# A change to a kernel

A Trainium2 kernel in raw Bass. Each change is traced through the code before it is run; then its result is given, and at the end why.

## The inputs

From the reference program:

~~~python
kernel_name = 'mk_pixart_resid_d2_seqx_r2_3b6e33'
~~~

The reference program's inputs, by name, type and shape:

~~~text
x: float32 [4, 2048, 512]
ctx_1024: float32 [4, 77, 512]
condB_tau: float32 [4]
fside_BxS2_0: float32 [4, 77]
L0_xcond_Wq: float32 [512, 512]
L0_xcond_bq: float32 [512]
L0_xcond_Wk: float32 [512, 512]
L0_xcond_bk: float32 [512]
L0_xcond_Wv: float32 [512, 512]
L0_xcond_bv: float32 [512]
L0_xcond_Wo: float32 [512, 512]
L0_xcond_bo: float32 [512]
L0_ffn_Win: float32 [512, 64]
L0_ffn_bin_: float32 [64]
L0_ffn_W1: float32 [64, 16]
L0_ffn_b1: float32 [64, 16]
L0_ffn_W2: float32 [64, 16]
L0_ffn_b2: float32 [64]
L0_ffn_Wout: float32 [64, 512]
L0_ffn_bout: float32 [512]
L1_xcond_Wq: float32 [512, 512]
L1_xcond_bq: float32 [512]
L1_xcond_Wk: float32 [512, 512]
L1_xcond_bk: float32 [512]
L1_xcond_Wv: float32 [512, 512]
L1_xcond_bv: float32 [512]
L1_xcond_Wo: float32 [512, 512]
L1_xcond_bo: float32 [512]
L1_ffn_ln_w: float32 [512]
L1_ffn_ln_b: float32 [512]
L1_ffn_Wqkv: float32 [1536, 512]
L1_ffn_Wout_l: float32 [512, 512]
L1_ffn_rt_q: float32 [1, 512]
L1_ffn_rt_kv: float32 [1, 512]
L1_ffn_gamma: float32 [512]
L1_ffn_Wq: float32 [512, 512]
L1_ffn_Wkv: float32 [1024, 512]
L1_ffn_Wout_h: float32 [512, 512]
L1_ffn_null_kv: float32 [2, 8, 64]
L1_ffn_null_q: float32 [512]
~~~

## The kernel

This version passes the check below. Parts that the changes do not touch are left out, as marked.

~~~python
import math
from contextlib import ExitStack
import concourse.bass as bass
from concourse import mybir
ALU = mybir.AluOpType
ACT = mybir.ActivationFunctionType
X = mybir.AxisListType.X
F = mybir.dt.float32
I32 = mybir.dt.int32
R = mybir.dt.float32r
B, S, D = 4, 2048, 512
NK = 77
NQ, NKV = 256, 512
NT = B * S // 128
NB = NT // 4
# ... lines 16 to 26 left out
    def wait_ge(self, sem, v):
        if v <= 0:
            return
        v += self.base.get(sem.name, 0)
        if v > self.top.get(sem.name, 0):
            self.top[sem.name] = v
            self.eng.wait_ge(sem, v)
class Banks:
    def __init__(self, pool):
        self.pool, self.turn, self.at, self.item = list(pool), 0, {}, {}
    def take(self, item):
        bank = self.pool[self.turn % len(self.pool)]
        self.turn += 1
        before = self.item.get(bank)
        self.item[bank], self.at[item] = item, bank
        return bank, before
# ... lines 43 to 48 left out
def again(*ended):
    for sem, v in ended:
        Once.base[sem.name] = v
    return [sem for sem, v in ended]
# ... lines 53 to 58 left out
PREP = (0, 2, 4, 6, 8, 10, 12, 15, 17, 19, 21)
LATE = (12, 13, 14, 15, 16, 17, 18, 19, 20, 21, 22)
FEED = (0, 2, 4, 6, 8, 10, 12, 14, 15, 16, 17, 18, 19, 20, 21, 22, 23)
def slot_a(z, prep, feed, kv, setkv, loadx, loadx19, new_q, new_o, raws, wbias):
    p, s = divmod(z, 24)
    if p == 0 and s < 8:
        setkv(1, s)
# ... lines 66 to 78 left out
    if p < 31:
        if (p + 1) % 4 == 0 and s in (0, 3):
            kv((p + 1) // 4, s // 3)
        at = LATE if p in (15, 16, 17) else PREP
        if s in at:
            prep(p + 1, at.index(s))
    f, s = divmod(z - 33, 24)
    if 0 <= f < NB and s in FEED:
        feed(f, FEED.index(s))
def walk_a(scores=nothing, softexp=nothing, ptrans=nothing, pv=nothing, otrans=nothing, wo=nothing, route=nothing,
           prep=nothing, feed=nothing, kv=nothing, setkv=nothing, loadx=nothing, loadx19=nothing, new_q=nothing,
           new_o=nothing, raws=nothing, wbias=nothing):
    side = (prep, feed, kv, setkv, loadx, loadx19, new_q, new_o, raws, wbias)
    kv(0, 0)
    kv(0, 1)
    for k in range(11):
        prep(0, k)
    for n in range(2 * NT + 3):
        cur, p1, p2 = n < 2 * NT, 1 <= n <= 2 * NT, 2 <= n < 2 * NT + 2
        if n - 3 >= NT:
            route(n - 3)
        if cur:
            scores(n, 0)
            scores(n, 1)
        if p2:
            otrans(n - 2)
        if p1:
            ptrans(n - 1, 0)
        if cur:
            scores(n, 2)
        if p1:
            ptrans(n - 1, 1)
        if cur:
            scores(n, 3)
        slot_a(6 * n, *side)
        if p1:
            ptrans(n - 1, 2)
        slot_a(6 * n + 1, *side)
        if p1:
            ptrans(n - 1, 3)
        if p2:
            wo(n - 2)
        slot_a(6 * n + 2, *side)
        if p1:
            pv(n - 1, 0)
        slot_a(6 * n + 3, *side)
        if p1:
            pv(n - 1, 1)
        if cur:
            softexp(n)
        slot_a(6 * n + 4, *side)
        slot_a(6 * n + 5, *side)
def slot_b(z, prep, gath):
    p, s = divmod(z, 16)
    if p + 1 < NB:
# ... lines 134 to 136 left out
    if z >= 4 * (NT - 3):
        gath(0, z - 4 * (NT - 3))
def walk_b(prep=nothing, wl=nothing, scores=nothing, softexp=nothing, ptrans=nothing, pv=nothing, otrans=nothing,
           wo=nothing, loadxy=nothing, rt=nothing, gath=nothing, loadh=nothing):
# ... lines 141 to 149 left out
    for n in range(NT + 2):
        cur, p1, p2 = n < NT, 1 <= n <= NT, n >= 2
        z = 4 * (n + 1)
        if n == NT - 4:
            loadh()
        if cur:
            loadxy(n)
            scores(n, 0)
        if p2:
            otrans(n - 2)
        rt(6 * n)
        if cur:
            scores(n, 1)
# ... lines 163 to 171 left out
        if p2:
            wo(n - 2, 0)
        if p1:
            ptrans(n - 1, 3)
        if p2:
            wo(n - 2, 1)
        slot_b(z + 1, prep, gath)
        rt(6 * n + 3)
        if p1:
            pv(n - 1, 0)
        slot_b(z + 2, prep, gath)
        rt(6 * n + 4)
        if p1:
            pv(n - 1, 1)
# ... lines 186 to 189 left out
def slot_c(z, gath, prep):
    b, s = divmod(z, 32)
# ... lines 192 to 198 left out
def walk_c(split=nothing, gath=nothing, prep=nothing, scores=nothing, trans=nothing, pv=nothing, wout=nothing):
# ... lines 200 to 206 left out
    for m in range(69):
        if m < 64:
            scores(m)
# ... lines 210 to 213 left out
        if 3 <= m < 67:
            pv(m - 3)
        if 4 <= m < 68 and (m - 4) % 8 == 7:
            wout((m - 4) // 8)
def build(nc, a, out):
    PE, V, A, G, SY = nc.tensor, nc.vector, nc.scalar, nc.gpsimd, nc.sync
    Once.base.clear()
    pe, ve, ac, gp, sy = (Once(e) for e in (PE, V, A, G, SY))
    with ExitStack() as top:
        def sems(names):
            return [top.enter_context(nc.semaphore(s)) for s in names.split()]
        def dram(name, shape):
            return nc.dram_tensor(name, shape, F, kind="Internal").ap()
# ... lines 227 to 232 left out
        X3d = dram("x3_scratch", (B * S, D))
        X2d = dram("x2_scratch", (B * S, D))
        Yd = dram("y_scratch", (B * S, D))
        Vd = dram("v_scratch", (2, B, 16, NK, 33))
        cumd = dram("cum_scratch", (8, S))
        fd = dram("f_scratch", (2 * B * S, 1))
        stage_end, = sems("stage_end")
        def barrier(n):
            for e, w in ((PE, pe), (V, ve), (A, ac), (G, gp), (SY, sy)):
                e.drain().then_inc(stage_end, 1)
                w.wait_ge(stage_end, 5 * n)
        def mms(outp, pairs):
            for i, (l, r) in enumerate(pairs):
                m = PE.matmul(outp, l, r, start=(i == 0), stop=(i == len(pairs) - 1))
            return m
        def mms3(outp, parts, first=True, final=True):
            for i, (lh, ll, rh, rl) in enumerate(parts):
                PE.matmul(outp, lh, rh, start=(first and i == 0), stop=False)
                PE.matmul(outp, lh, rl, start=False, stop=False)
                m = PE.matmul(outp, ll, rh, start=False, stop=(final and i == len(parts) - 1))
            return m
        def turn4(bank, src):
            for c in range(4):
                m = PE.transpose(ps[:, bank, 128 * c:128 * c + 128], src[:, 128 * c:128 * c + 128], ident[:, :])
            return m
        def quad(bank):
            return ps[:, bank, :].rearrange("p (c n) -> p c n", c=4)
        sb = alloc(top)
        ps = top.enter_context(nc.psum_tensor("ps", [128, 8, 512], F))
# ... lines 262 to 264 left out
        scol = sb("scol", [128, 2, NT])
        mvx = sb("mvx", [128, NT, 2])
        rsx = sb("rsx", [128, NT])
        comb = sb("comb", [128, NT])
# ... lines 269 to 276 left out
        at = arena("arena_x", 8192)
        xT = [at(f"xT{i}", 4096 * i, [128, 2, 4, D], R) for i in (0, 1)]
        raw = at("raw", 0, [128, 4, 3 * D])
        QU, Sw = at("QU", 0, [128, 2, 4, D]), at("Sw", 4096, [128, 2, 2048])
        hi = [at("Wkv0", 0, [128, 4, 2 * D], R), at("Wh0", 4096, [128, 4, D], R), at("Who0", 6144, [128, 4, D], R)]
        ld_ident, ld_raw, ld_cb = sems("ld_ident ld_raw ld_cb")
        v_chain, = sems("v_chain")
        vc = Chain(v_chain)
        pa = ExitStack()
        sb = alloc(pa)
        st, mv = sb("st", [128, 2, 4, 6]), sb("mv", [128, 2, 4, 2])
        vepsl, nm_, rs = sb("vepsl", [128, 2, 4]), sb("nm_", [128, 2, 4]), sb("rs", [128, 2, 4])
        Wq = [sb(f"Wq{i}", [128, 4, D], R) for i in (0, 1)]
        Wo = [sb(f"Wo{i}", [128, 4, D], R) for i in (0, 1)]
        Win = [sb(f"Win{i}", [128, 4, 128], R) for i in (0, 1)]
        OTp = [sb(f"OTp{i}", [128, 2, 4, 128], R) for i in (0, 1)]
        bq = sb("bq", [128, 2, 4])
# ... lines 294 to 300 stand in the diff
        dlt = sb("dlt", [128, B, NK])
        XB = sb("XB", [128, 4, 4, D])
        QT = sb("QT", [128, 2, 4, D])
        Sb = sb("Sb", [128, 2, 16 * NK])
        PT = sb("PT", [103, 12, 128])
        mx = sb("mx", [128, 2, 16])
        sTa = sb("sTa", [128, 3 * D])
        sT, junk, acc = (sTa[:, i * D:i * D + D] for i in (0, 1, 2))
        stage = sb("vstage", [NK, 16, 33])
# ... lines 310 to 312 left out
        vx, nmx = sb("vx", [128, NT]), sb("nmx", [128, NT])
        kc = sb("kc", [128, 16])
        tau = kc[:, 12:16]
        ctxT = sTa[:, 0:4 * B * NK].rearrange("p (k n) -> p k n", k=4)
        b2t = sTa[0:64, 4 * B * NK:4 * B * NK + 128]
        wk, wv = XB[:, 2, :, :], XB[:, 3, :, :]
        win4 = zx[:, :].rearrange("p (k m) -> p k m", k=4)
        xin = a["x"].rearrange("(n t p) d -> n p t d", t=4, p=128)
        X2 = X2d.rearrange("(n t p) d -> n p t d", t=4, p=128)
        ld_ctx, ld_small, ld_wk, ld_wv, ld_wq, ld_wo, ld_win = sems("ld_ctx ld_small ld_wk ld_wv ld_wq ld_wo ld_win")
        ld_x = sems("ld_x0 ld_x1 ld_x2 ld_x3")
        ld_VB = sems("ld_VB0 ld_VB1")
        st_V, = sems("st_V")
        st_x2 = sems("st_x20 st_x21")
        st_x3 = sems("st_x30 st_x31 st_x32 st_x33")
        pe_kv, pe_bias, pe_q, pe_s, pe_pt, pe_pv, pe_ot, pe_wo, pe_win, pe_wout = sems(
            "pe_kv pe_bias pe_q pe_s pe_pt pe_pv pe_ot pe_wo pe_win pe_wout")
        pe_xt = sems("pe_xt0 pe_xt1")
        v_init, v_kv, v_feed, v_wlo, v_kb = sems("v_init v_kv v_feed v_wlo v_kb")
        v_eps, v_xlo = sems("v_eps0 v_eps1"), sems("v_xlo0 v_xlo1")
        v_sadd, v_max, v_on, v_olo, v_x, v_vx, v_sc, v_comb, v_acc, v_xf, v_bl = sems(
            "v_sadd v_max v_on v_olo v_x v_vx v_sc v_comb v_acc v_xf v_bl")
        a_whi, a_q, a_exp, a_pt, a_ohi, a_st, a_relu, a_zx = sems("a_whi a_q a_exp a_pt a_ohi a_st a_relu a_zx")
        a_ln, a_xhi = sems("a_ln0 a_ln1"), sems("a_xhi0 a_xhi1")
        g_chain, g_sub, g_rx, g_cf = sems("g_chain g_sub g_rx g_cf")
# ... lines 338 to 344 stand in the diff
                 "xT": lambda s, u, t: (v_xlo[s], 4 * u + t + 1),
                 "Q": lambda u, c: (a_q, 4 * u + c + 1),
                 "win": lambda u: (a_st, u + 1),
                 "wout": lambda u, t: (v_xf, 4 * u + t + 1),
                 "S": lambda n, g: (v_sadd, 4 * n + g + 1),
                 "PT": lambda n, g: (a_pt, 4 * n + g + 1),
                 "PV": lambda n, f: (v_on, 2 * n + f + 1),
                 "OT": lambda n: (v_olo, n + 1),
                 "Wo": lambda n: (v_x, n + 1),
# ... lines 354 to 365 stand in the diff
            return XB[:, ring(u) % 4, :, :]
        def x_loaded(u):
            return ld_x[ring(u) % 4], 16 * (ring(u) // 4 + 1)
        def batch(n):
            return n % NT // 16
        def kvi(n):
            return n // 16
        def tensor_a():
            def setkv(L, k):
                if k < 4:
                    p = take("K", L, k)
                    pe.wait_ge(ld_wk, 16 * (L + 1))
                    pe.wait_ge(ld_ctx, 64)
                    mms(ps[:, p, 0:B * NK], [(wk[:, i, 128 * k:128 * k + 128], ctxT[:, i, :])
                                             for i in range(4)]).then_inc(pe_kv, 1)
                else:
                    p = take("V", L, k - 4)
                    pe.wait_ge(ld_wv, 16 * (L + 1))
                    o = NK * (k - 4)
                    mms(ps[0:NK, p, :], [(ctxT[:, i, o:o + NK], wv[:, i, :]) for i in range(4)]).then_inc(pe_kv, 1)
            def turn(s, u, t):
                p = take("xT", s, u, t)
# ... lines 388 to 390 left out
            def prep(u, k):
                if 3 <= k < 7:
                    turn(0, u, k - 3)
                elif k >= 7:
                    c = k - 7
                    p = take("Q", u, c)
                    pe.wait_ge(v_xlo[0], 4 * u + 4)
                    pe.wait_ge(v_wlo, WQ[u // NB])
                    q = slice(128 * c, 128 * c + 128)
                    mms3(ps[:, p, :], [(Wq[0][:, i, q], Wq[1][:, i, q], xT[0][:, 0, i, :], xT[1][:, 0, i, :])
                                       for i in range(4)]).then_inc(pe_q, 1)
            def feed(u, k):
                if 3 <= k < 7:
                    turn(1, u, k - 3)
                elif k == 7:
                    p = take("win", u)
                    pe.wait_ge(v_xlo[1], 4 * u + 4)
                    pe.wait_ge(v_wlo, WIN)
                    mms3(ps[:, p, :], [(Win[0][:, i, :], Win[1][:, i, :], xT[0][:, 1, i, :], xT[1][:, 1, i, :])
                                       for i in range(4)]).then_inc(pe_win, 1)
                elif k >= 13:
                    t = k - 13
                    p = take("wout", u, t)
                    pe.wait_ge(v_acc, 8 * (u + 1))
                    mms(ps[:, p, :], [(acc[:, 128 * t:128 * t + 128], Wout[:, :])]).then_inc(pe_wout, 1)
            def scores(n, g):
                u, t = divmod(n, 4)
# ... lines 418 to 425 stand in the diff
                for c in range(3):
                    o = 308 * g + OFF3[c]
                    m = PE.transpose(ps[0:103, p, 128 * c:128 * c + 128], Sb[:, n % 2, o:o + 103], ident[:, :])
                m.then_inc(pe_pt, 1)
            def pv(n, f):
                p = take("PV", n, f)
                pe.wait_ge(a_pt, 4 * n + 4)
                pe.wait_ge(ld_VB[kvi(n) % 2], 96 * (kvi(n) // 2 + 1))
                for j in range(2):
                    g = 2 * f + j
                    for c in range(3):
                        o = 132 * j + 33 * c
                        m = PE.matmul(ps[:, p, o:o + 66], PT[:, 3 * g + c, :], VB[kvi(n) % 2][:, g, c, :],
                                      start=(j == 0 and c == 0), stop=(j == 1 and c == 2), skip_group_check=True)
                m.then_inc(pe_pv, 1)
            def otrans(n):
                p = take("OT", n)
                pe.wait_ge(v_on, 2 * n + 2)
                turn4(p, On[:, n % 2, :]).then_inc(pe_ot, 1)
            def wo(n):
                p = take("Wo", n)
                pe.wait_ge(v_olo, n + 1)
                pe.wait_ge(v_wlo, WO[n // NT])
                mms3(ps[:, p, :], [(OTp[0][:, n % 2, c, :], OTp[1][:, n % 2, c, :], Wo[0][:, c, :], Wo[1][:, c, :])
                                   for c in range(4)]).then_inc(pe_wo, 1)
            def wbias(k):
                if k in (4, 8):
                    p = take("wb", k // 4 - 1)
                    pe.wait_ge(ld_raw, 64)
                    for c in range(k - 4, k):
                        for i in range(4):
                            m = PE.matmul(ps[:, p, c:c + 1], raw[:, i, 128 * c:128 * c + 128], lnwb[:, 4 + i:5 + i],
                                          start=(i == 0), stop=(i == 3))
                    m.then_inc(pe_bias, 1)
                elif k == 9:
                    p = take("wbo")
                    pe.wait_ge(g_cf, 4)
                    mms(ps[:, p, :], [(cF[:, 128 * i:128 * i + 128], raw[:, i, 2 * D:3 * D])
                                      for i in range(4)]).then_inc(pe_bias, 1)
            for k in range(8):
                setkv(0, k)
            p = take("b2")
            pe.wait_ge(v_feed, 2)
            pe.wait_ge(ld_small, 176)
            mms(ps[:, p, :], [(b2t[:, :], Wout[0:64, :])]).then_inc(pe_bias, 1)
            walk_a(scores=scores, ptrans=ptrans, pv=pv, otrans=otrans, wo=wo, prep=prep, feed=feed, setkv=setkv,
                   wbias=wbias)
        def vector_a():
            def setkv(L, k):
                if k < 4:
                    ve.wait_ge(pe_kv, 8 * L + k + 1)
                    ve.wait_ge(v_init, 2)
                    p = bank("K", L, k)
                    for b in range(B):
                        m = V.tensor_scalar(KT[L][:, k, NK * b:NK * b + NK], ps[:, p, NK * b:NK * b + NK],
                                            kc[:, 4 * L + k:4 * L + k + 1], tau[:, b:b + 1], ALU.add, ALU.mult)
                    m.then_inc(v_kv, 1)
                else:
                    b = k - 4
                    ve.wait_ge(pe_kv, 8 * L + k + 1)
                    ve.wait_ge(st_V, 16 * (4 * L + b))
                    V.tensor_tensor(stage[:, :, 0:32],
                                    ps[0:NK, bank("V", L, b), :].rearrange("p (h d) -> p h d", h=16),
                                    hh[0:NK, L, :].rearrange("p (h d) -> p h d", h=16), ALU.add).then_inc(v_kv, 1)
# ... lines 490 to 507 left out
            def low(s, u, t):
                ve.wait_ge(a_xhi[s], 4 * u + t + 1)
                q = slice(128 * t, 128 * t + 128)
                V.tensor_tensor(xT[1][:, s, :, q], quad(bank("xT", s, u, t)), xT[0][:, s, :, q].bitcast(F),
                                ALU.subtract).then_inc(v_xlo[s], 1)
# ... lines 513 to 519 left out
            def feed(u, k):
# ... lines 521 to 526 left out
                elif 8 <= k < 13:
                    for j in range(max(1, 2 * (k - 8) - 1), 2 * (k - 8) + 1):
                        ve.wait_ge(a_relu, 8 * u + j)
                        h = hh[:, (j - 1) % 2, :]
                        if j == 1:
                            ve.wait_ge(pe_wout, 4 * u)
                            V.tensor_scalar(acc, h, fcol[:, 16:17], None, ALU.mult).then_inc(v_acc, 1)
                        else:
                            ve.wait_ge(v_acc, 8 * u + j - 1)
                            V.scalar_tensor_tensor(acc, h, fcol[:, 15 + j:16 + j], acc,
                                                   ALU.mult, ALU.add).then_inc(v_acc, 1)
                elif k >= 13:
                    t = k - 13
                    ve.wait_ge(pe_wout, 4 * u + t + 1)
                    ve.wait_ge(g_bias[1], 4 * u + t + 1)
                    x = x_of(u)[:, t, :]
                    V.tensor_tensor(x, ps[:, bank("wout", u, t), :], x, ALU.add).then_inc(v_xf, 1)
            def kv(i, part):
                if part:
                    return
                L, b = divmod(i, 4)
                ve.wait_ge(v_init, 1)
# ... lines 549 to 555 stand in the diff
                V.tensor_tensor(Wq[1][:, k, :], XB[:, 0, k, :], Wq[0][:, k, :].bitcast(F),
                                ALU.subtract).then_inc(v_wlo, 1)
            def new_o():
                for k in range(4):
                    ve.wait_ge(a_whi, 17 + k)
                    V.tensor_tensor(Wo[1][:, k, :], XB[:, 0, k, :], Wo[0][:, k, :].bitcast(F),
                                    ALU.subtract).then_inc(v_wlo, 1)
            def scores(n, g):
                ve.wait_ge(pe_s, 4 * n + g + 1)
# ... lines 565 to 572 stand in the diff
                    V.tensor_reduce(mx[:, s, :], Sb[:, s, :].rearrange("p (h k) -> p h k", h=16), X,
                                    ALU.max).then_inc(v_max, 1)
            def pv(n, f):
                ov = ps[:, bank("PV", n, f), 0:264].rearrange("p (h e) -> p h e", e=33)
                ve.wait_ge(pe_pv, 2 * n + f + 1)
                ve.wait_ge(pe_ot, n - 1)
                V.reciprocal(rc[:, f, :], ov[:, :, 32]).then_inc(v_chain, vc.up())
                ve.wait_ge(v_chain, vc.n)
                V.tensor_tensor(On[:, n % 2, 256 * f:256 * f + 256].rearrange("p (h d) -> p h d", h=8),
                                ov[:, :, 0:32], last(rc[:, f, :], 32), ALU.mult).then_inc(v_on, 1)
            def otrans(n):
                ve.wait_ge(a_ohi, n + 1)
                V.tensor_tensor(OTp[1][:, n % 2, :, :], quad(bank("OT", n)), OTp[0][:, n % 2, :, :].bitcast(F),
                                ALU.subtract).then_inc(v_olo, 1)
            def wo(n):
                u, t = divmod(n, 4)
# ... lines 589 to 591 left out
                V.tensor_tensor(x, ps[:, bank("Wo", n), :], x, ALU.add).then_inc(v_x, 1)
                if n >= NT:
                    m = n - NT
# ... lines 595 to 600 left out
                    V.tensor_scalar(vx[:, m:m + 1], mvx[:, m, 1:2], 1e-5, None, ALU.add).then_inc(v_vx, 1)
            def route(n):
                m = n - NT
# ... lines 604 to 609 left out
                if m % 4 == 3:
                    q = slice(m - 3, m + 1)
# ... lines 612 to 616 left out
                    V.tensor_scalar(comb[:, q], comb[:, q], 1e-5, None, ALU.add).then_inc(v_comb, 1)
            def wbias(k):
                if k in (4, 8):
                    c = k - 4
                    ve.wait_ge(pe_bias, k // 4 + 1)
                    V.tensor_scalar(bl[:, c:c + 4], ps[:, bank("wb", c // 4), c:c + 4], (0.125, 1.0)[c // 4], None,
                                    ALU.mult).then_inc(v_bl, 1)
                elif k == 9:
                    ve.wait_ge(pe_bias, 4)
                    ve.wait_ge(g_bias[0], 2 * NT)
                    V.tensor_copy(bo[:, :], ps[:, bank("wbo"), :]).then_inc(v_bl, 1)
            for k in (0, 1):
                V.memset(KB[k][:, :, :], 0.0)
                V.memset(VB[k][:, :, :, :], 0.0)
            V.memset(stage[:, :, :], 1.0).then_inc(v_init, 1)
            ve.wait_ge(ld_ctx, 64)
            V.tensor_scalar(kc[:, 12:16], kc[:, 8:12], ISQ, None, ALU.mult).then_inc(v_init, 1)
            ve.wait_ge(ld_small, 176)
            V.tensor_scalar(dlt[:, :, :], dlt[:, :, :], ISQ, None, ALU.mult).then_inc(v_init, 1)
            ve.wait_ge(v_init, 1)
            for k in range(8):
                setkv(0, k)
            for k in range(4):
                ve.wait_ge(a_whi, k + 1)
                V.tensor_tensor(Wq[1][:, k, :], QT[:, 0, k, :], Wq[0][:, k, :].bitcast(F),
                                ALU.subtract).then_inc(v_wlo, 1)
            V.scalar_tensor_tensor(fcol[:, 8:16], fcol[:, 0:8], fcol[:, 24:25], fcol[:, 8:16],
                                   ALU.mult, ALU.add).then_inc(v_feed, 1)
            V.tensor_copy(b2t[:, :], fcol[0:64, 25:26].broadcast_to([64, 128])).then_inc(v_feed, 1)
            ve.wait_ge(pe_bias, 1)
            V.tensor_tensor(cF[:, :], ps[:, bank("b2"), :], cF[:, :], ALU.add).then_inc(v_feed, 1)
            for k in range(4):
                ve.wait_ge(a_whi, k + 5)
                V.tensor_tensor(Wo[1][:, k, :], QT[:, 1, k, :], Wo[0][:, k, :].bitcast(F),
                                ALU.subtract).then_inc(v_wlo, 1)
            for k in range(4):
                ve.wait_ge(a_whi, k + 9)
                V.tensor_tensor(Win[1][:, k, :], win4[:, k, :], Win[0][:, k, :].bitcast(F),
                                ALU.subtract).then_inc(v_wlo, 1)
            walk_a(scores=scores, pv=pv, otrans=otrans, wo=wo, route=route, prep=prep, feed=feed, kv=kv, setkv=setkv,
                   new_q=new_q, new_o=new_o, wbias=wbias)
        def scalar_a():
            def ln(s, u, t):
                ac.wait_ge(g_nm[s], u + 1)
                if s:
                    ac.wait_ge(v_x, 4 * u + t + 1)
                else:
                    ac.wait_ge(*x_loaded(u))
                ac.wait_ge(pe_xt[s], 4 * u + t - 1)
                A.activation(xn[:, 2 * s + t % 2, :], x_of(u)[:, t, :], ACT.Identity, bias=nm_[:, s, t:t + 1],
                             scale=rs[:, s, t:t + 1]).then_inc(a_ln[s], 1)
            def turn(s, u, t):
# ... lines 669 to 675 left out
                A.copy(xT[0][:, s, :, 128 * t:128 * t + 128], quad(bank("xT", s, u, t))).then_inc(a_xhi[s], 1)
            def prep(u, k):
# ... lines 678 to 681 left out
                elif k >= 7:
                    c = k - 7
                    ac.wait_ge(pe_q, 4 * u + c + 1)
                    ac.wait_ge(pe_s, 16 * (u - 1))
                    ac.wait_ge(ld_small, 176)
                    if u < 2:
                        ac.wait_ge(v_wlo, WO[0])
                    A.activation(QT[:, u % 2, c, :], ps[:, bank("Q", u, c), :], ACT.Identity,
                                 bias=bq[:, u // NB, c:c + 1]).then_inc(a_q, 1)
            def feed(u, k):
# ... lines 692 to 695 left out
                elif k == 7:
                    ac.wait_ge(pe_win, u + 1)
                    ac.wait_ge(pe_kv, 16)
                    A.copy(sT, ps[:, bank("win", u), :]).then_inc(a_st, 1)
                elif 8 <= k < 13:
                    ac.wait_ge(a_st, u + 1)
                    ac.wait_ge(v_feed, 2)
                    ac.wait_ge(v_kv, 16)
                    for j in range(max(0, 2 * (k - 8) - 1), min(2 * (k - 8) + 1, 8)):
                        ac.wait_ge(v_acc, 8 * u + j - 1)
                        A.activation(hh[:, j % 2, :], sT, ACT.Relu, bias=fcol[:, 8 + j:9 + j],
                                     scale=fcol[:, j:j + 1]).then_inc(a_relu, 1)
            def new_q(k):
                ac.wait_ge(ld_x[0], 80)
                ac.wait_ge(pe_q, 4 * NB)
                A.copy(Wq[0][:, k, :], XB[:, 0, k, :]).then_inc(a_whi, 1)
            def new_o():
                ac.wait_ge(ld_wo, 32)
                ac.wait_ge(pe_wo, NT)
# ... lines 715 to 719 left out
            def ptrans(n, g):
                ac.wait_ge(pe_pt, 4 * n + g + 1)
                ac.wait_ge(pe_pv, 2 * n)
                A.copy(PT[:, 3 * g:3 * g + 3, :],
                       ps[0:103, bank("PT", n, g), 0:384].rearrange("p (c n) -> p c n", c=3)).then_inc(a_pt, 1)
            def otrans(n):
                ac.wait_ge(pe_ot, n + 1)
                ac.wait_ge(pe_wo, n - 1)
                A.copy(OTp[0][:, n % 2, :, :], quad(bank("OT", n))).then_inc(a_ohi, 1)
            def route(n):
                m = n - NT
# ... lines 731 to 741 left out
            for k in range(4):
                A.copy(Wq[0][:, k, :], QT[:, 0, k, :]).then_inc(a_whi, 1)
            ac.wait_ge(ld_wo, 16)
            for k in range(4):
                A.copy(Wo[0][:, k, :], QT[:, 1, k, :]).then_inc(a_whi, 1)
# ... lines 747 to 749 left out
            walk_a(softexp=softexp, ptrans=ptrans, otrans=otrans, route=route, prep=prep, feed=feed, new_q=new_q,
                   new_o=new_o)
        def gpsimd_a():
# ... lines 753 to 757 left out
            def bias(s, u, t):
                row = cF if s else bo
                if s:
                    gp.wait_ge(v_feed, 3)
                else:
                    gp.wait_ge(ld_small, 176)
                    gp.wait_ge(ld_wq, 16 * (u // NB + 1))
# ... lines 765 to 774 left out
            def feed(u, k):
                some(1, u, k)
            def scores(n, g):
                if g == 3:
                    sv = Sb[:, n % 2, :].rearrange("p (h k) -> p h k", h=16)
                    gp.wait_ge(v_max, n + 1)
                    G.tensor_tensor(sv, sv, last(mx[:, n % 2, :], NK), ALU.subtract).then_inc(g_sub, 1)
            def wo(n):
                if n >= NT:
                    m = n - NT
                    gp.wait_ge(v_vx, m + 1)
# ... lines 786 to 788 left out
            def route(n):
                m = n - NT
                if m % 4 == 3:
                    q = slice(m - 3, m + 1)
# ... lines 793 to 796 left out
            def wbias(k):
                if k == 0:
                    gp.wait_ge(g_bias[1], NT)
# ... lines 800 to 804 left out
            walk_a(scores=scores, wo=wo, route=route, prep=prep, feed=feed, wbias=wbias)
        def sync_a():
            def setkv(L, k):
                if k >= 4:
                    sy.wait_ge(v_kv, 8 * L + k + 1)
                    SY.dma_start(Vd[L, k - 4].rearrange("h k e -> k h e"), stage[:, :, :]).then_inc(st_V, 16)
            def kv(i, part):
                if not part:
                    return
                L, b = divmod(i, 4)
                s = i % 2
                sy.wait_ge(v_init, 1)
                sy.wait_ge(st_V, 64 * (L + 1))
                sy.wait_ge(pe_pv, 32 * (i - 1))
                for c, k, k0, n, r0, c0 in SEGS:
                    SY.dma_start(VB[s][r0:r0 + n, :, c, c0:c0 + 33],
                                 Vd[L, b].rearrange("(g i) k e -> i k g e", i=4)[k, k0:k0 + n]).then_inc(ld_VB[s], 16)
            def block(u):
                if u < NB:
                    SY.dma_start(x_of(u), xin[u]).then_inc(ld_x[ring(u) % 4], 16)
                else:
                    sy.wait_ge(st_x2[u % 2], 16 * ((u - NB) // 2 + 1))
                    SY.dma_start(x_of(u), X2[u - NB]).then_inc(ld_x[ring(u) % 4], 16)
# ... lines 828 to 846 left out
            def loadx19():
                sy.wait_ge(v_wlo, WO[1])
                block(19)
            def done_x(u):
                sy.wait_ge(a_zx, 4 * (u - NB) + 4)
                for t in range(4):
                    m = 4 * (u - NB) + t
                    sy.wait_ge(st_x3[t], 16 * (m // 4 + 1))
            def new_q(k):
                if k == 3:
                    sy.wait_ge(v_wlo, WQ[1])
                    SY.dma_start(XB[:, 0, :, :], a["wo1"]).then_inc(ld_wo, 16)
                    sy.wait_ge(g_bias[0], NT)
                    SY.dma_start(bo[:, :], a["bo1"]).then_inc(ld_wq, 16)
            def feed(u, k):
# ... lines 862 to 864 left out
            def wo(n):
                if n >= NT:
                    m = n - NT
# ... lines 868 to 870 left out
            def raws():
                sy.wait_ge(pe_q, 8 * NB)
                sy.wait_ge(pe_win, NB)
# ... lines 874 to 878 left out
            SY.dma_start(hh[0:NK, 0, :], a["bv0"]).then_inc(ld_ctx, 16)
            SY.dma_start(hh[0:NK, 1, :], a["bv1"]).then_inc(ld_ctx, 16)
            block(0)
            SY.dma_start(QT[:, 0, :, :], a["wq0"]).then_inc(ld_wq, 16)
# ... lines 883 to 886 left out
            SY.dma_start(QT[:, 1, :, :], a["wo0"]).then_inc(ld_wo, 16)
# ... lines 888 to 890 left out
            for k in range(8):
                setkv(0, k)
            walk_a(wo=wo, feed=feed, kv=kv, setkv=setkv, loadx=loadx, loadx19=loadx19, new_q=new_q, raws=raws)
            for i in range(4):
                sy.wait_ge(st_x3[i], 16 * NB)
# ... lines 896 to 902 left out
        at = arena("arena_w", 12288)
        Wl = [at(f"Wl{i}", 6144 * i, [128, 4, 3 * D], R) for i in (0, 1)]
        places = (("Wkv", 0, 2 * D), ("Wh", 4096, D), ("Who", 6144, D))
        wc = [at(n + "r", o, [128, 4, m]) for n, o, m in places]
        lo = [at(n + "1", o, [128, 4, m], R) for n, o, m in places]
        XH = at("XH", 8192, [128, 8, D])
        sb = alloc(top)
# ... lines 910 to 913 left out
        sb = alloc(pb)
# ... lines 915 to 926 left out
        rout = sb("route", [128, 4, 128])
# ... lines 928 to 933 left out
        smax, na, M, part, lnv, T, cand, dd, sel = (rcol[:, i:i + 1] for i in (1, 2, 3, 4, 5, 6, 7, 8, 9))
        logk, kcol = cols[:, 4:5], cols[:, 5:6]
        ld_w2, ld_h = sems("ld_w2 ld_h")
        ld_xl = sems(" ".join(f"ld_xl{i}" for i in range(6)))
        ld_xy, st_y = sems("ld_xy0 ld_xy1 ld_xy2"), sems("st_y0 st_y1 st_y2")
        st_o = sems("st_o0 st_o1")
        st_rt, = sems("st_rt")
        b_xt, b_qk, b_v, b_s, b_pt, b_pv, b_ot, b_wo, b_rt = sems(
            "b_xt b_qk b_v b_s b_pt b_pv b_ot b_wo b_rt")
        bv_ln, bv_xlo, bv_wl, bv_v, bv_sadd, bv_max, bv_on, bv_y, bv_z, bv_idx, bv_rt, bv_cum = sems(
            "bv_ln bv_xlo bv_wl bv_v bv_sadd bv_max bv_on bv_y bv_z bv_idx bv_rt bv_cum")
        ba_xhi, ba_wl, ba_qk, ba_exp, ba_pt, ba_ot, ba_e, ba_ln = sems(
            "ba_xhi ba_wl ba_qk ba_exp ba_pt ba_ot ba_e ba_ln")
        bg_one, bg_tail, bg_edge, bg_sub, bg_yo = sems("bg_one bg_tail bg_edge bg_sub bg_yo")
        gx = sems(" ".join(f"gx{i}" for i in range(6)))
        gf = sems("gf0 gf1 gf2")
        h_eps, h_z, h_norm, h_rs, h_sq, h_pow = sems("h_eps h_z h_norm h_rs h_sq h_pow")
# ... lines 951 to 964 left out
        def take_b(kind, *key):
            bank, before = pool_b[kind].take((kind, *key))
            if before:
                pe.wait_ge(*freed_b[before[0]](*before[1:]))
# ... lines 969 to 995 left out
        def tensor_b():
            def prep(i, k):
# ... lines 998 to 1002 left out
                elif 6 <= k < 14:
                    kind, c = ("Q", k - 6) if k < 10 else ("K", k - 10)
# ... lines 1005 to 1018 left out
            def scores(n, p):
# ... lines 1020 to 1035 left out
            def pv(n, p):
# ... lines 1037 to 1046 left out
            def otrans(n):
# ... lines 1048 to 1050 left out
            def wo(n, part):
# ... lines 1052 to 1060 left out
            def rt(k):
# ... lines 1062 to 1072 left out
                elif k < BITS - 2:
                    it, part_ = lse(k)
                    if part_ == 2:
                        p = take_b("rt", it)
                        pe.wait_ge(ba_e, it)
                        PE.matmul(ps[:, p, 0:1], grp[:, :], part, start=True, stop=True).then_inc(b_rt, 1)
                elif BITS < k < BITS + 31:
                    p = take_b("rt", ITERS + k - BITS - 1)
                    pe.wait_ge(bv_z, 3 + ITERS - 1 + k - BITS)
                    PE.matmul(ps[:, p, 0:1], grp[:, :], part, start=True, stop=True).then_inc(b_rt, 1)
                elif k == BITS + 31:
# ... lines 1084 to 1086 left out
                    PE.matmul(ps[:, p, 1:2], tri[:, :], rcol[:, 11:12], start=True, stop=True).then_inc(b_rt, 1)
                elif k == BITS + 33:
                    p = take_b("rt", ITERS + 31)
                    pe.wait_ge(bv_z, 3 + ITERS + 31)
                    PE.matmul(ps[:, p, 0:1], tri[:, :], cb[:, 127:128], start=True, stop=True).then_inc(b_rt, 1)
# ... lines 1092 to 1095 left out
        def vector_b():
# ... lines 1097 to 1127 left out
            def scores(n, p):
# ... lines 1129 to 1141 left out
            def pv(n, p):
# ... lines 1143 to 1149 left out
            def wo(n, part):
# ... lines 1151 to 1155 left out
            def rt(k):
# ... lines 1157 to 1169 left out
                elif k == 2:
# ... lines 1171 to 1173 left out
                    V.tensor_scalar(na, logk, -1.0, math.log(S), ALU.mult, ALU.add).then_inc(v_chain, vc.up())
# ... lines 1175 to 1190 left out
                elif k < BITS + 31:
# ... lines 1192 to 1201 left out
                    if q < 30:
# ... lines 1203 to 1206 left out
                        V.tensor_scalar(zr[:, :], sr[:, :], cand, 0.0, ALU.is_ge, ALU.add,
                                        accum_out=part).then_inc(bv_z, 1)
# ... lines 1209 to 1250 left out
            def index(g, q, s):
                r, b = divmod(g, 4)
# ... lines 1253 to 1261 left out
                if q == 3 and s == (2, 3)[r]:
# ... lines 1263 to 1266 left out
                    V.tensor_scalar(idxf[:, c0:c1], idxf[:, c0:c1], float(S * b), None, ALU.add).then_inc(v_chain, vc.up())
                    ve.wait_ge(v_chain, vc.n)
                    V.tensor_copy(idx[:, c0:c1], idxf[:, c0:c1])
                    V.tensor_scalar(idxf[:, c0:c1], idxf[:, c0:c1], float(B * S * r), None, ALU.add).then_inc(v_chain, vc.up())
                    ve.wait_ge(v_chain, vc.n)
                    V.tensor_copy(idxs[:, c0:c1], idxf[:, c0:c1]).then_inc(bv_rt, 1)
            walk_b(prep=prep, wl=wl, scores=scores, pv=pv, wo=wo, rt=rt, gath=gath_v)
# ... lines 1274 to 1325 left out
        c_rms, c_fin = sems("c_rms c_fin")
        def scalar_b():
            def prep(i, k):
                if 1 <= k < 5:
                    n = 4 * i + k - 1
                    q = slice(64 + 128 * (k - 1), 192 + 128 * (k - 1))
# ... lines 1332 to 1353 left out
            def otrans(n):
# ... lines 1355 to 1360 left out
            def rt(k):
                if LSE <= k < BITS - 2:
                    it, part_ = lse(k)
                    if part_ == 1:
                        ac.wait_ge(bv_z, 2 + it)
                        A.activation(er[:, :], zr[:, :], ACT.Exp, accum_out=part).then_inc(ba_e, 1)
# ... lines 1367 to 1372 left out
            walk_b(prep=prep, wl=wl, ptrans=ptrans, otrans=otrans, softexp=softexp, rt=rt, gath=gath_a)
        def gpsimd_b():
# ... lines 1375 to 1394 left out
            def scores(n, p):
# ... lines 1396 to 1399 left out
            def wo(n, part):
                if part:
# ... lines 1402 to 1407 left out
            walk_b(prep=prep, scores=scores, wo=wo, gath=gath_g)
        def sync_b():
# ... lines 1410 to 1412 left out
            def prep(i, k):
                if k < 4 and 4 * i + k + 6 < NT:
# ... lines 1415 to 1419 left out
            def wo(n, part):
                if part:
# ... lines 1422 to 1437 left out
            def loadh():
                sy.wait_ge(b_v, 68)
                sy.wait_ge(b_qk, 8 * NB)
# ... lines 1441 to 1447 left out
            walk_b(prep=prep, loadxy=loadxy, wo=wo, rt=rt, loadh=loadh)
            for k in range(3):
                sy.wait_ge(st_y[k], 16 * ((NT - 1 - k) // 3 + 1))
            for k in range(2):
                sy.wait_ge(st_o[k], 16 * (NT // 2))
# ... lines 1453 to 1461 left out
        sb = alloc(pc)
# ... lines 1463 to 1465 left out
        yg = sb("yg", [128, 3, 2, D])
        xh = [sb(f"xh{i}", [128, 4, 768], R) for i in (0, 1)]
        QH, KH = sb("QH", [128, 2, 4, 256]), sb("KH", [128, 2, 4, 512])
        VH = sb("VH", [128, 2, 4, 8, 65])
        PH, PTH = sb("PH", [128, 3, D]), sb("PTH", [128, 2, 4, 128])
        sn, nm, m0, pn = (sb(s, [128, 2, 8]) for s in ("sn", "nm", "m0", "pn"))
        on2 = sb("on2", [128, 2, 4, 65])
        oh = sb("oh", [128, 2, D])
        ld_nul, = sems("ld_nul")
        gy, sc = sems("gy0 gy1 gy2"), sems("sc0 sc1")
        c_xt, c_q, c_k, c_v, c_sn = again((pe_xt[0], 2 * NT), (pe_q, 8 * NB), (pe_wout, NT), (pe_xt[1], NT), (pe_win, NB))
        c_s, c_pt, c_pv, c_ot, c_wo = again((pe_s, 8 * NT), (pe_pt, 8 * NT), (pe_pv, 4 * NT), (pe_ot, 2 * NT), (pe_wo, 2 * NT))
        cv_w, cv_xlo, cv_v, cv_sn, cv_nm = again((v_acc, 8 * NB), (v_xlo[0], 2 * NT), (v_kb, 32), (v_vx, NT), (v_max, 2 * NT))
        cv_pn, cv_on2, cv_on, cv_olo = again((v_comb, NB), (v_sadd, 8 * NT), (v_on, 4 * NT), (v_olo, 2 * NT))
        ca_w, ca_xhi, ca_q, ca_k, ca_exp = again((a_relu, 8 * NB), (a_xhi[0], 2 * NT), (a_q, 8 * NB), (a_st, NB), (a_exp, 2 * NT))
        ca_pn, ca_pt, ca_ohi = again((a_zx, NT), (a_pt, 8 * NT), (a_ohi, 2 * NT))
        cg_one, = sems("cg_one")
        pool_c = {"S": Banks((0, 1, 2)), "PV": Banks((3,))}
        turns_c, mains_c = Banks((4, 5)), Banks((6, 7))
        pool_c.update({k: turns_c for k in ("xT", "PT", "OT")})
        pool_c.update({k: mains_c for k in ("Q", "K", "V", "sn", "Wo")})
        freed_c = {"S": lambda m: (ca_exp, m + 1),
                   "PV": lambda x: (cv_on2, 2 * x + 2),
                   "xT": lambda x: (cv_xlo, x + 1),
                   "PT": lambda m: (ca_pt, m + 1),
# ... lines 1491 to 1493 left out
                   "V": lambda b, c: (cv_v, 4 * b + c + 1),
                   "sn": lambda g: (cv_sn, g + 1),
                   "Wo": lambda g: (c_fin, g + 1)}
        def take_c(kind, *key):
            bank, before = pool_c[kind].take((kind, *key))
            if before:
                pe.wait_ge(*freed_c[before[0]](*before[1:]))
            return bank
        def bank_c(kind, *key):
            return pool_c[kind].at[kind, *key]
        def tensor_c():
            def prep(b, k):
# ... lines 1506 to 1510 left out
                elif 7 <= k < 11:
                    c = k - 7
                    p = take_c("Q", b, c)
                    pe.wait_ge(cv_xlo, 6 * b + 6)
                    pe.wait_ge(cv_w, 4)
                    q = slice(128 * c, 128 * c + 128)
                    mms3(ps[:, p, 0:256], [(Wh[0][:, i, q], Wh[1][:, i, q], xh[0][:, i, 0:256], xh[1][:, i, 0:256])
                                           for i in range(4)]).then_inc(c_q, 1)
                elif 11 <= k < 15:
                    c = k - 11
                    p = take_c("K", b, c)
                    pe.wait_ge(cv_w, 8)
                    q = slice(128 * c, 128 * c + 128)
                    mms3(ps[:, p, :], [(Wkv[0][:, i, q], Wkv[1][:, i, q], xh[0][:, i, 256:768], xh[1][:, i, 256:768])
                                       for i in range(4)]).then_inc(c_k, 1)
                elif k >= 15:
                    j = k - 15
                    p = take_c("V", b, j)
                    q = slice(256 + 128 * j, 384 + 128 * j)
                    mms3(ps[:, p, :], [(xh[0][:, i, q], xh[1][:, i, q], Wkv[0][:, i, D:2 * D], Wkv[1][:, i, D:2 * D])
                                       for i in range(4)]).then_inc(c_v, 1)
            def scores(m):
                g, h = divmod(m, 8)
                b, qt = divmod(g, 2)
                q = slice(128 * qt, 128 * qt + 128)
                if h == 0:
# ... lines 1537 to 1539 left out
                    mms(ps[:, p, 0:8], [(QH[:, b % 2, c, q], nkb[:, c, :]) for c in range(4)]).then_inc(c_sn, 1)
                p = take_c("S", m)
                pe.wait_ge(ca_k, 4 * b + 4)
                r = slice(64 * (h % 2), 64 * (h % 2) + 64)
                PE.matmul(ps[:, p, :], QH[r, b % 2, h // 2, q], KH[r, b % 2, h // 2, :],
# ... lines 1545 to 1549 left out
            def pv(m):
# ... lines 1551 to 1553 left out
                pe.wait_ge(cv_v, 4 * b + 4)
                for c in range(4):
                    i = PE.matmul(ps[:, p, 65 * j:65 * j + 65], PTH[:, m % 2, c, :], VH[:, b % 2, c, h, :],
                                  start=(c == 0), stop=(c == 3))
                i.then_inc(c_pv, 1)
            def wout(g):
# ... lines 1560 to 1564 left out
                pe.wait_ge(cv_w, 12)
                mms3(ps[:, p, :], [(OTh[0][:, g % 2, c, :], OTh[1][:, g % 2, c, :], Who[0][:, c, :], Who[1][:, c, :])
                                   for c in range(4)]).then_inc(c_wo, 1)
            walk_c(prep=prep, scores=scores, trans=trans, pv=pv, wout=wout)
        def vector_c():
            def split(w):
                h, l, src = (Wh, Wkv, Who)[w]
                for k in range(4):
                    ve.wait_ge(ca_w, 4 * w + k + 1)
                    if w < 2:
                        V.scalar_tensor_tensor(l[:, k, :], src[:, k, :], gam[:, k:k + 1], h[:, k, :].bitcast(F),
                                               ALU.mult, ALU.subtract).then_inc(cv_w, 1)
                    else:
                        V.tensor_tensor(l[:, k, :], src[:, k, :], h[:, k, :].bitcast(F),
                                        ALU.subtract).then_inc(cv_w, 1)
            def rms(x):
                b, j = divmod(x, 6)
# ... lines 1582 to 1585 left out
            def prep(b, k):
                if k < 6:
# ... lines 1588 to 1593 left out
                    q = slice(128 * k, 128 * k + 128)
                    V.tensor_tensor(xh[1][:, :, q], quad(bank_c("xT", x)), xh[0][:, :, q].bitcast(F),
                                    ALU.subtract).then_inc(cv_xlo, 1)
                elif k >= 15:
# ... lines 1598 to 1602 left out
                    V.tensor_scalar(VH[:, b % 2, j, :, 0:64],
                                    ps[:, bank_c("V", b, j), :].rearrange("p (h d) -> p h d", h=8),
                                    fg[:, b % 3, 2 + j:3 + j], None, ALU.mult).then_inc(cv_v, 1)
            def scores(m):
                g, h = divmod(m, 8)
                s = g % 2
                if h == 0:
# ... lines 1610 to 1612 left out
                    V.tensor_copy(sn[:, s, :], ps[:, bank_c("sn", g), 0:8]).then_inc(cv_sn, 1)
                ve.wait_ge(c_s, m + 1)
                V.tensor_reduce(m0[:, s, h:h + 1], ps[:, bank_c("S", m), :], X, ALU.max).then_inc(v_chain, vc.up())
                ve.wait_ge(v_chain, vc.n)
                ve.wait_ge(ca_exp, 8 * (g - 1) + h + 1 - 8)
                V.tensor_scalar(nm[:, s, h:h + 1], m0[:, s, h:h + 1], sn[:, s, h:h + 1], -1.0,
                                ALU.max, ALU.mult).then_inc(cv_nm, 1)
                if h % 4 == 3:
                    q = slice(h - 3, h + 1)
                    ve.wait_ge(cv_nm, m + 1)
                    V.tensor_tensor(pn[:, s, q], sn[:, s, q], nm[:, s, q], ALU.add).then_inc(cv_pn, 1)
            def pv(m):
# ... lines 1625 to 1627 left out
                g, p = divmod(x, 2)
# ... lines 1629 to 1643 left out
            def wout(g):
                b, qt = divmod(g, 2)
# ... lines 1646 to 1654 left out
            walk_c(split=split, gath=gath_v, prep=prep, scores=scores, pv=pv, wout=wout)
        def scalar_c():
# ... lines 1657 to 1677 left out
            def scores(m):
                g, h = divmod(m, 8)
                s = g % 2
                ac.wait_ge(cv_nm, m + 1)
                ac.wait_ge(c_pt, m - 2)
                A.activation(PH[:, m % 3, :], ps[:, bank_c("S", m), :], ACT.Exp, bias=nm[:, s, h:h + 1]).then_inc(ca_exp, 1)
                if h % 4 == 3:
                    q = slice(h - 3, h + 1)
# ... lines 1686 to 1695 left out
            walk_c(split=split, gath=gath_a, prep=prep, scores=scores, trans=trans, wout=wout)
# ... lines 1697 to 1734 left out
    for L in (0, 1):
# ... lines 1736 to 1802 left out
~~~

## The check

Each version is built for the chip and then run in the instruction-level simulator with its race detector on. The run must end, and the outputs must be finite and agree with the reference within bounds. A version can fail by a data race, a semaphore race, a deadlock, NaN or inf, wrong values, a read of memory that it has not written, or a refusal by the build. The simulator fills memory that was never written with NaN and refuses most reads of bytes that still belong to an earlier tile.

## Change 1, to the kernel above

~~~diff
--- before.py
+++ after.py
@@ -294,7 +294,7 @@
         cF = sb("cF", [128, D])
         rt_ = sb("rt", [128, 2, D])
         KT = [sb(f"KT{L}", [128, 4, B * NK]) for L in (0, 1)]
-        KB = [sb(f"KB{s}", [128, 4, 4 * NK]) for s in (0, 1)]
+        KB = [sb(f"KB{s}", [128, 4, 2 * NK]) for s in (0, 1)]
         VB = [sb(f"VB{s}", [103, 4, 3, 66]) for s in (0, 1)]
         Wout = sb("Wout", [128, D])
         fcol = sb("fcol", [128, 32])
@@ -338,7 +338,7 @@
         g_nm, g_bias = sems("g_nm0 g_nm1"), sems("g_bias0 g_bias1")
         gc = Chain(g_chain)
         WQ, WO, WIN = (4, 16), (8, 20), 12
-        banks = Banks(range(8))
+        banks, pairs_a = Banks((4, 5, 6, 7)), Banks((0, 2))
         freed = {"K": lambda L, c: (v_kv, 8 * L + c + 1),
                  "V": lambda L, b: (v_kv, 8 * L + b + 5),
                  "b2": lambda: (v_feed, 3),
@@ -354,12 +354,12 @@
                  "wb": lambda k: (v_bl, k + 1),
                  "wbo": lambda: (v_bl, 3)}
         def take(kind, *key):
-            bank, before = banks.take((kind, *key))
+            bank, before = (pairs_a if kind == "S" else banks).take((kind, *key))
             if before:
                 pe.wait_ge(*freed[before[0]](*before[1:]))
             return bank
         def bank(kind, *key):
-            return banks.at[kind, *key]
+            return (pairs_a if kind == "S" else banks).at[kind, *key]
         def ring(u):
             return u if u < NB else u + 1
         def x_of(u):
@@ -418,8 +418,11 @@
                 p = take("S", n, g)
                 pe.wait_ge(a_q, 4 * u + 4)
                 pe.wait_ge(v_kb, 4 * (kvi(n) + 1))
-                mms(ps[:, p, 0:308], [(QT[:, u % 2, g, 128 * t:128 * t + 128],
-                                       KB[kvi(n) % 2][:, g, :])]).then_inc(pe_s, 1)
+                for h in range(2):
+                    r = slice(64 * h, 64 * h + 64)
+                    m = PE.matmul(ps[:, p + h, 0:2 * NK], QT[r, u % 2, g, 128 * t:128 * t + 128],
+                                  KB[kvi(n) % 2][r, g, :], start=True, stop=True)
+                m.then_inc(pe_s, 1)
             def ptrans(n, g):
                 p = take("PT", n, g)
                 pe.wait_ge(a_exp, n + 1)
@@ -549,7 +552,7 @@
                 ve.wait_ge(v_kv, 8 * L + 4)
                 ve.wait_ge(pe_s, 64 * (i - 1))
                 for k in range(4):
-                    V.tensor_copy(KB[i % 2][32 * k:32 * k + 32, :, NK * k:NK * k + NK],
+                    V.tensor_copy(KB[i % 2][32 * k:32 * k + 32, :, NK * (k % 2):NK * (k % 2) + NK],
                                   KT[L][32 * k:32 * k + 32, :, NK * b:NK * b + NK]).then_inc(v_kb, 1)
             def new_q(k):
                 ve.wait_ge(a_whi, 13 + k)
@@ -565,8 +568,9 @@
                 ve.wait_ge(pe_pt, 4 * (n - 1))
                 ve.wait_ge(v_init, 3)
                 s = n % 2
+                p = bank("S", n, g)
                 V.tensor_tensor(Sb[:, s, 308 * g:308 * g + 308].rearrange("p (i k) -> p i k", i=4),
-                                ps[:, bank("S", n, g), 0:308].rearrange("p (i k) -> p i k", i=4),
+                                ps[:, p:p + 2, 0:2 * NK].rearrange("p b (i k) -> p b i k", i=2),
                                 mid(dlt[:, batch(n), :], 4), ALU.add).then_inc(v_sadd, 1)
                 if g == 3:
                     ve.wait_ge(v_sadd, 4 * n + 4)
~~~

### Trace

1. The diff, in order.
- `KB` shrinks from `[128, 4, 4*NK]` to `[128, 4, 2*NK]` (308 to 154 columns per chunk).
- `banks` goes from 8 banks to (4,5,6,7). A new `pairs_a = Banks((0, 2))` is added.
- `take` and `bank` send kind "S" to `pairs_a` and everything else to `banks`.
- PE `scores`: one K=128 matmul of 308 columns becomes two K=64 matmuls of 154 columns, into banks p and p+1, with one `pe_s` increment on the second.
- V `kv`: the column block is now `NK * (k % 2)`.
- V `scores`: in0 is `ps[:, p:p + 2, 0:2 * NK]` viewed as p b i k.

2. KB contents. Chunk g holds four heads of 32 rows. Copies k=0..3 write rows 0-31 at columns 0-76, rows 32-63 at 77-153, rows 64-95 at 0-76, and rows 96-127 at 77-153. The matmul h=0 reads rows 0-63, where the other head's rows are zero in each column block. The zeros come from `V.memset(KB[k][:, :, :], 0.0)`, and V `kv` waits `v_init` 1 before copying. Refills for later i write the same blocks, so the zeros survive. All 154 columns are written on all 128 rows.

3. Arithmetic. Old column 77k of bank p was head k. New: heads 0,1 are in bank p and heads 2,3 in bank p+1. Reading b, i, k in order gives heads 0,1,2,3, which lands in `Sb[:, s, 308*g ...]` in the old order: 2*2*77 = 308 = 4*77. The dropped products were all with zeros. `dlt` repeats the same 77 values for four heads, so each element keeps its partner.

4. Legality of the matmuls. Both operands of h=1 start at partition 64 and have 64 rows, a 0/32/64/96 start. Both are fp32, as before. The output is 154 fp32 = 616 bytes, inside one 2048-byte bank. Each has start and stop set. The stage C `scores` uses 64-row slices of the same form.

5. Do the two row tiles collide? The Trainium skill's PSUM page says that TensorE writes from different row tiles into one bank × quadrant at the same time raise a collision. Bank p in {0,2} is only ever written by h=0, and p+1 in {1,3} only by h=1. No other kind takes 0-3 in stage A, since `banks` holds 4-7. The two tiles therefore never share a bank.

6. Is one increment enough? `m.then_inc(pe_s, 1)` sits on h=1. The skill's TensorE page states that MATMULs are in strict order at start and end, tiles included, so an increment on the last covers both. The count stays 4 per n: `16 * (u - 1)` for QT reuse and `64 * (i - 1)` for KB reuse are still 4 per tile times 4, and times 16 tiles per batch.

7. Reuse of the S pairs. S(0,0) takes 0, S(0,1) takes 2, and S(0,2) takes 0 with before = S(0,0), waiting `v_sadd` 1. S(0,3) waits `v_sadd` 2. A middle trip, S(5,0), has before = S(4,2) and waits 4*4+3 = 19. The last, S(127,3), waits for S(127,1): 510. The V add that raises this reads both banks of the pair in one instruction, so p+1 is freed with p. In `scores`, V has no wait on later PE work: `pe_pt` 4(n-1) is met by ptrans(n-2,3), issued in the iteration before.

8. V's read. An input spanning two banks is allowed: the skill's errata page says that trn2 reads several PSUM banks in one instruction. Only in0 is in PSUM; dlt and Sb are in SBUF. Its free pattern is [512,2],[77,2],[1,77], three free dims, and the inner two join to one run of 154.

9. Do shapes match? The output and in1 are (128,4,77) and in0 is (128,2,2,77). Counts agree at 308 per partition, and the hardware walks each pattern by itself. Whether the builder wants equal shapes rather than equal counts is not printed, and the Trainium skill does not say. This stays an open risk of a build refusal, not a shown fault.

10. Can four banks for the other kinds deadlock? A take now waits on the item four takes back. Such an item must be released at its own walk position or before the fifth take. In the prologue K(0,0..3) take 4-7, and V(0,0) waits `v_kv` 1. V does `setkv(0,0..7)` in order, waiting only on `pe_kv`, `v_init` and `st_V`. "b2" waits for V(0,0), `v_kv` 5. No cycle appears.

11. In the walk: PT is freed by ACT's `ptrans` at the same position. Its wait `pe_pv` 2n is met by pv(n-1,1), earlier. OT is freed by V's `otrans`, after ACT's copy, whose `pe_wo` n-1 needs wo(n-2), two iterations earlier. PV is freed by V `pv`, needing `pe_ot` n-1, earlier. Wo is freed at V `wo`. Q is freed by ACT at k>=7. Its `v_wlo` WO[0]=8 comes from V's prologue, and V's needed `pe_bias` 1 comes from "b2", before the PE walk. win is freed by ACT at k==7, and `pe_kv` 16 was reached long before z=33. wout is freed by V at k>=13. All are same-position releases.

12. xT is freed by `v_xlo[s]`, raised in `low`. The call sites in V's `prep` and `feed` are left out. If they lagged a step, wout, PT and wout could come between, and the next PT would then wait for a `low` behind V's own `wo`. At u=0 the walk has prep(0,3..6) and then Q at k=7, which waits `v_xlo[0]` 4, so PE's Q comes after all four `low`. That fits both zero lag and one step of lag. The printed lines do not settle it. PE and ACT use k-3 for the turn, which suggests that V does so too.

13. Bias items: wb and wbo are taken and freed at the same wbias step. wbo's release also needs `g_bias[0]` 2*NT = 128, raised by GpSimd; its calls are partly left out. Nothing printed ties it to later PE work.

14. Bank conflicts between engines: every take in 4-7 waits for the release of its last holder, and S is apart. Stage B uses its own pools after a barrier, so leftover stage A items do not matter.

15. Weighing. The arithmetic, layout, counts and bank separation hold. The riskiest new access is V's two-bank read against PE's rewrite, closed by the S entry's wait on `v_sadd` in `take`. What remains is the rank mismatch of the V operands, and unseen `low` positions with half the banks. The expected result is a pass, with a build refusal or a deadlock as the lesser chances.

Verdict before the run: it passes the check (chance of passing: 77 in 100).

### Result

The version passed the check. It also gave the right result on a Trainium2 chip.

## Why change 1 passed

A near version failed with a data race:

~~~text
PsumBankConflict: PSUM bank conflict (core 0): DVE READ(ps) and the earlier PE WRITE(ps) both use PSUM bank 0, partitions 0-31, and nothing orders them: the earlier instruction is PE instruction #110 and engine DVE is only synchronized with PE instructions through #101.
Prior Instruction I-189 :  PE Matmult out=[dt.float32@ps_set+384:[[4096, 128], [1, 77]]] in=[dt.float32@KT0_set+924:[[1232, 32], [1, 77]], dt.float32@QT_set+1536:[[4096, 32], [1, 128]]] start_tensor_calc=True stop_tensor_calc=True tile_size=(32, 128) tile_position=(0, 0) 
[cut]
~~~

From that version to this one (the hunks that bear on the fault; 6 others are left out):

~~~diff
--- before.py
+++ after.py
@@ -338,5 +339,5 @@
         gc = Chain(g_chain)
         WQ, WO, WIN = (4, 16), (8, 20), 12
-        banks = Banks((4, 5, 6, 7))
+        banks, pairs_a = Banks((4, 5, 6, 7)), Banks((0, 2))
         freed = {"K": lambda L, c: (v_kv, 8 * L + c + 1),
                  "V": lambda L, b: (v_kv, 8 * L + b + 5),
@@ -346,4 +347,5 @@
                  "win": lambda u: (a_st, u + 1),
                  "wout": lambda u, t: (v_xf, 4 * u + t + 1),
+                 "S": lambda n, g: (v_sadd, 4 * n + g + 1),
                  "PT": lambda n, g: (a_pt, 4 * n + g + 1),
                  "PV": lambda n, f: (v_on, 2 * n + f + 1),
@@ -353,10 +355,10 @@
                  "wbo": lambda: (v_bl, 3)}
         def take(kind, *key):
-            bank, before = banks.take((kind, *key))
+            bank, before = (pairs_a if kind == "S" else banks).take((kind, *key))
             if before:
                 pe.wait_ge(*freed[before[0]](*before[1:]))
             return bank
         def bank(kind, *key):
-            return banks.at[kind, *key]
+            return (pairs_a if kind == "S" else banks).at[kind, *key]
         def ring(u):
             return u if u < NB else u + 1
@@ -414,12 +416,11 @@
             def scores(n, g):
                 u, t = divmod(n, 4)
-                o = NK * batch(n)
-                pe.wait_ge(v_sadd, 4 * n + g - 3)
+                p = take("S", n, g)
                 pe.wait_ge(a_q, 4 * u + 4)
-                pe.wait_ge(v_kv, 8 * (n // NT) + 4)
-                for i in range(4):
-                    r = slice(32 * i, 32 * i + 32)
-                    m = PE.matmul(ps[:, i, 128 * g:128 * g + NK], QT[r, u % 2, g, 128 * t:128 * t + 128],
-                                  KT[n // NT][r, g, o:o + NK], start=True, stop=True)
+                pe.wait_ge(v_kb, 4 * (kvi(n) + 1))
+                for h in range(2):
+                    r = slice(64 * h, 64 * h + 64)
+                    m = PE.matmul(ps[:, p + h, 0:2 * NK], QT[r, u % 2, g, 128 * t:128 * t + 128],
+                                  KB[kvi(n) % 2][r, g, :], start=True, stop=True)
                 m.then_inc(pe_s, 1)
             def ptrans(n, g):
@@ -558,6 +569,7 @@
                 ve.wait_ge(v_init, 3)
                 s = n % 2
+                p = bank("S", n, g)
                 V.tensor_tensor(Sb[:, s, 308 * g:308 * g + 308].rearrange("p (i k) -> p i k", i=4),
-                                ps[:, 0:4, 128 * g:128 * g + NK],
+                                ps[:, p:p + 2, 0:2 * NK].rearrange("p b (i k) -> p b i k", i=2),
                                 mid(dlt[:, batch(n), :], 4), ALU.add).then_inc(v_sadd, 1)
                 if g == 3:
~~~

The easiest place to break is the S score banks. PE writes the next groups while DVE adds the current one into `Sb`. The message shows the rule: an unordered PE write and DVE read of the same PSUM bank and quadrant conflict, even at different columns. The Trainium skill's PSUM page says the same.

In the near version, every group g wrote banks 0 to 3 at column `128 * g`, and DVE read `ps[:, 0:4, 128 * g:128 * g + NK]`. The wait `pe.wait_ge(v_sadd, 4 * n + g - 3)` covers only the same g of the previous tile. At n = 0, g = 3 it is 0, so nothing is waited for. The named write is that group: offset 384 = 128·3, KT0 924 = 3·308, QT 1536 = 3·512. With four matmuls per group, #101 likely ends g = 0, so DVE was likely reading g = 0.

Here `Banks((0, 2))` gives successive groups different pairs. The entry `"S": lambda n, g: (v_sadd, 4 * n + g + 1)` makes `take` wait for the add two groups back before that pair is rewritten. DVE waits `pe_s`, raised on the h = 1 matmul. TensorE matmuls complete in order, so both banks are ready. The two row tiles h = 0 and h = 1 also write different banks.

The trace in hindsight. Step 7 decided it: pair reuse waits for the add two groups back, recounted as 19 for S(5,0) and 510 for S(127,3). Step 5 closed the row-tile question and step 6 the single increment. 

The pass settles step 9's doubt: the builder accepts in0 of shape (128,2,2,77) beside (128,4,77). It also settles step 12's doubt about a deadlock with four banks, though the lag of `low` stays unprinted. Steps 12 and 13 name left-out call sites. Step 14 rests partly on them too, since the stage A/B barrier call and the definition of `pool_b` are not printed. The correct chip run agrees with the bank separation in steps 5 and 7.

To carry over. When PSUM banks of a kernel are re-dealt, check for each bank and quadrant, not for each column range, that a wait separates one engine's read from the next PE write. Check also that concurrent row tiles do not write the same bank and quadrant.
